# Start-up of the first attention pair: evacuating the replicated queries and keys on two engines, with an earlier replication on the tensor engine

A Trainium2 kernel in raw Bass, reviewed for correctness before it was run.

## The reference

~~~python
import numpy as np
import jax
import jax.numpy as jnp
def _softmax(x, axis=-1):
    return jax.nn.softmax(x, axis=axis)
def _gelu(x):
    return jax.nn.gelu(x, approximate=True)
def _silu(x):
    return jax.nn.silu(x)
def _sigmoid(x):
    return jax.nn.sigmoid(x)
def _layernorm(x, axis=-1, eps=1e-05):
    m = jnp.mean(x, axis=axis, keepdims=True)
    v = jnp.var(x, axis=axis, keepdims=True)
    return (x - m) / jnp.sqrt(v + eps)
def _scatter_add(tgt, idx, src, axis=0):
    return tgt.at[idx].add(src)
def _segment_sum(src, seg, n):
    return jax.ops.segment_sum(src, seg, n)
kernel_name = 'mk_conv_seq_d4_conv_nchw256_r4_f172ab'
def setup_inputs(seed: int=0):
    np.random.seed(seed)
    _w = jnp.asarray
    def _rec_inputs():
        import jax
        import jax.numpy as jnp
        _gk = jax.random.key(seed)
        x = 7.22e-05 + 1 * jax.random.normal(jax.random.fold_in(_gk, 1), (8, 64, 16, 16), jnp.float32)
        return x
    x = _rec_inputs()
    def _L0_conv_setup():
        import jax, jax.numpy as jnp
        import numpy as np
        key = jax.random.key(seed)
        ks = jax.random.split(key, 6)
        B, C, W, H = (8, 64, 16, 16)
        Cq, Cv = (C // 8, C // 2)
        x = jax.random.normal(ks[0], (B, C, W, H), dtype=jnp.float32)
        Wq = jax.random.normal(ks[1], (Cq, C), dtype=jnp.float32) / np.sqrt(C)
        Wk = jax.random.normal(ks[2], (Cq, C), dtype=jnp.float32) / np.sqrt(C)
        Wv = jax.random.normal(ks[3], (Cv, C), dtype=jnp.float32) / np.sqrt(C)
        Wo = jax.random.normal(ks[4], (C, Cv), dtype=jnp.float32) / np.sqrt(Cv)
        gamma = jax.random.normal(ks[5], (1,), dtype=jnp.float32) * 0.1
        return {'x': x, 'Wq': Wq, 'bq': jnp.zeros((Cq,), jnp.float32), 'Wk': Wk, 'bk': jnp.zeros((Cq,), jnp.float32), 'Wv': Wv, 'bv': jnp.zeros((Cv,), jnp.float32), 'Wo': Wo, 'bo': jnp.zeros((C,), jnp.float32), 'gamma': gamma}
    _L0_conv_all = _L0_conv_setup()
    _L0_conv_in = {k: v for k, v in _L0_conv_all.items() if k in ('Wq', 'bq', 'Wk', 'bk', 'Wv', 'bv', 'Wo', 'bo', 'gamma')}
    del _L0_conv_all
    def _L1_conv_setup():
        import jax, jax.numpy as jnp
        import numpy as np
        TEMPERATURE = 1.0
        key = jax.random.key(seed)
        ks = jax.random.split(key, 7)
        B, C, H, W = (4, 64, 16, 16)
        Cqk = C // 8
        s = 0.02
        return {'x': jax.random.normal(ks[0], (B, C, H, W), dtype=jnp.float32), 'Wq': jax.random.normal(ks[1], (Cqk, C), dtype=jnp.float32) * s, 'bq': jax.random.normal(ks[2], (Cqk,), dtype=jnp.float32) * s, 'Wk': jax.random.normal(ks[3], (Cqk, C), dtype=jnp.float32) * s, 'bk': jax.random.normal(ks[4], (Cqk,), dtype=jnp.float32) * s, 'Wv': jax.random.normal(ks[5], (C, C), dtype=jnp.float32) * s, 'bv': jax.random.normal(ks[6], (C,), dtype=jnp.float32) * s}
    _L1_conv_all = _L1_conv_setup()
    _L1_conv_in = {k: v for k, v in _L1_conv_all.items() if k in ('Wq', 'bq', 'Wk', 'bk', 'Wv', 'bv')}
    del _L1_conv_all
    def _L2_conv_setup():
        import jax, jax.numpy as jnp
        import numpy as np
        EPS = 1e-05
        def batch_norm(x, gamma, beta):
            mean = jnp.mean(x, axis=(0, 2, 3), keepdims=True)
            var = jnp.mean((x - mean) ** 2, axis=(0, 2, 3), keepdims=True)
            xhat = (x - mean) * jax.lax.rsqrt(var + EPS)
            return xhat * gamma[None, :, None, None] + beta[None, :, None, None]
        def quantize_w1bit(w):
            E = jax.lax.stop_gradient(jnp.mean(jnp.abs(w)))
            wq = E * jnp.sign(w)
            return w + jax.lax.stop_gradient(wq - w)
        def conv3x3(x, w):
            return jax.lax.conv_general_dilated(x, w, window_strides=(1, 1), padding=((1, 1), (1, 1)), dimension_numbers=('NCHW', 'OIHW', 'NCHW'))
        key = jax.random.key(seed)
        ks = jax.random.split(key, 3)
        B, Cin, Cout, H, W = (32, 64, 64, 56, 56)
        return {'x': jax.random.normal(ks[0], (B, Cin, H, W), jnp.float32), 'gamma0': jnp.ones((Cin,), jnp.float32), 'beta0': jnp.zeros((Cin,), jnp.float32), 'w0': jax.random.normal(ks[1], (Cout, Cin, 3, 3), jnp.float32) * 0.05, 'gamma1': jnp.ones((Cout,), jnp.float32), 'beta1': jnp.zeros((Cout,), jnp.float32), 'w1': jax.random.normal(ks[2], (Cout, Cout, 3, 3), jnp.float32) * 0.05}
    _L2_conv_all = _L2_conv_setup()
    _L2_conv_in = {k: v for k, v in _L2_conv_all.items() if k in ('gamma0', 'beta0', 'w0', 'gamma1', 'beta1', 'w1')}
    del _L2_conv_all
    def _L3_conv_setup():
        import jax, jax.numpy as jnp
        import numpy as np
        EPS = 1e-05
        key = jax.random.key(seed)
        k1, k2, k3 = jax.random.split(key, 3)
        B, C, H, W = (32, 64, 56, 56)
        Cq = C // 4
        x = jax.random.normal(k1, (B, C, H, W), jnp.float32)
        weight = jnp.eye(4, dtype=jnp.float32)[:, :, None] + 0.1 * jax.random.normal(k2, (4, 4, Cq), jnp.float32)
        bias = 0.1 * jax.random.normal(k3, (4, Cq), jnp.float32)
        return {'x': x, 'weight': weight, 'bias': bias}
    _L3_conv_all = _L3_conv_setup()
    _L3_conv_in = {k: v for k, v in _L3_conv_all.items() if k in ('weight', 'bias')}
    del _L3_conv_all
    return {'x': x, 'L0_conv_Wq': _L0_conv_in['Wq'], 'L0_conv_bq': _L0_conv_in['bq'], 'L0_conv_Wk': _L0_conv_in['Wk'], 'L0_conv_bk': _L0_conv_in['bk'], 'L0_conv_Wv': _L0_conv_in['Wv'], 'L0_conv_bv': _L0_conv_in['bv'], 'L0_conv_Wo': _L0_conv_in['Wo'], 'L0_conv_bo': _L0_conv_in['bo'], 'L0_conv_gamma': _L0_conv_in['gamma'], 'L1_conv_Wq': _L1_conv_in['Wq'], 'L1_conv_bq': _L1_conv_in['bq'], 'L1_conv_Wk': _L1_conv_in['Wk'], 'L1_conv_bk': _L1_conv_in['bk'], 'L1_conv_Wv': _L1_conv_in['Wv'], 'L1_conv_bv': _L1_conv_in['bv'], 'L2_conv_gamma0': _L2_conv_in['gamma0'], 'L2_conv_beta0': _L2_conv_in['beta0'], 'L2_conv_w0': _L2_conv_in['w0'], 'L2_conv_gamma1': _L2_conv_in['gamma1'], 'L2_conv_beta1': _L2_conv_in['beta1'], 'L2_conv_w1': _L2_conv_in['w1'], 'L3_conv_weight': _L3_conv_in['weight'], 'L3_conv_bias': _L3_conv_in['bias']}
def reference(x, L0_conv_Wq, L0_conv_bq, L0_conv_Wk, L0_conv_bk, L0_conv_Wv, L0_conv_bv, L0_conv_Wo, L0_conv_bo, L0_conv_gamma, L1_conv_Wq, L1_conv_bq, L1_conv_Wk, L1_conv_bk, L1_conv_Wv, L1_conv_bv, L2_conv_gamma0, L2_conv_beta0, L2_conv_w0, L2_conv_gamma1, L2_conv_beta1, L2_conv_w1, L3_conv_weight, L3_conv_bias):
    import jax
    import jax.numpy as jnp
    def _L0_conv_ref(x, Wq, bq, Wk, bk, Wv, bv, Wo, bo, gamma):
        import jax, jax.numpy as jnp
        import numpy as np
        B, C, W, H = x.shape
        N = W * H
        xf = x.reshape(B, C, N)
        q = jnp.einsum('oc,bcn->bno', Wq, xf) + bq
        k = jnp.einsum('oc,bcn->bon', Wk, xf) + bk[:, None]
        v = jnp.einsum('oc,bcn->bon', Wv, xf) + bv[:, None]
        energy = jnp.einsum('bno,bom->bnm', q, k)
        attn = jax.nn.softmax(energy, axis=-1)
        out = jnp.einsum('bcj,bij->bci', v, attn)
        out = jnp.einsum('oc,bcn->bon', Wo, out) + bo[:, None]
        out = out.reshape(B, C, W, H)
        return gamma * out + x
    def _L1_conv_ref(x, Wq, bq, Wk, bk, Wv, bv):
        import jax, jax.numpy as jnp
        import numpy as np
        TEMPERATURE = 1.0
        B, C, H, W = x.shape
        N = H * W
        xf = x.reshape(B, C, N)
        q = jnp.einsum('oc,bcn->bno', Wq, xf) + bq
        k = jnp.einsum('oc,bcn->bon', Wk, xf) + bk[:, None]
        attn = jax.nn.softmax(jnp.einsum('bno,bom->bnm', q, k), axis=-1)
        v = jnp.einsum('oc,bcn->bon', Wv, xf) + bv[:, None]
        out = jnp.einsum('bcn,bmn->bcm', v, attn).reshape(B, C, H, W)
        return x + out * TEMPERATURE
    def _L2_conv_ref(x, gamma0, beta0, w0, gamma1, beta1, w1):
        import jax, jax.numpy as jnp
        import numpy as np
        EPS = 1e-05
        def batch_norm(x, gamma, beta):
            mean = jnp.mean(x, axis=(0, 2, 3), keepdims=True)
            var = jnp.mean((x - mean) ** 2, axis=(0, 2, 3), keepdims=True)
            xhat = (x - mean) * jax.lax.rsqrt(var + EPS)
            return xhat * gamma[None, :, None, None] + beta[None, :, None, None]
        def quantize_w1bit(w):
            E = jax.lax.stop_gradient(jnp.mean(jnp.abs(w)))
            wq = E * jnp.sign(w)
            return w + jax.lax.stop_gradient(wq - w)
        def conv3x3(x, w):
            return jax.lax.conv_general_dilated(x, w, window_strides=(1, 1), padding=((1, 1), (1, 1)), dimension_numbers=('NCHW', 'OIHW', 'NCHW'))
        out = jax.nn.relu(batch_norm(x, gamma0, beta0))
        shortcut = x
        out = conv3x3(out, quantize_w1bit(w0))
        out = jax.nn.relu(batch_norm(out, gamma1, beta1))
        out = conv3x3(out, quantize_w1bit(w1))
        return out + shortcut
    def _L3_conv_ref(x, weight, bias):
        import jax, jax.numpy as jnp
        import numpy as np
        EPS = 1e-05
        B, C, H, W = x.shape
        Cq = C // 4
        N = B * H * W
        xq = jnp.transpose(x.reshape(B, 4, Cq, H, W), (1, 0, 2, 3, 4))
        mean = xq.mean(axis=(1, 3, 4))
        xc = xq - mean[:, None, :, None, None]
        perm = jnp.transpose(xc, (2, 0, 1, 3, 4)).reshape(Cq, 4, N)
        cov = jnp.einsum('cqn,cpn->cqp', perm, perm) / N
        A = cov + EPS * jnp.eye(4, dtype=x.dtype)
        L = jnp.linalg.cholesky(A)
        U = jnp.swapaxes(L, -1, -2)
        z = jax.scipy.linalg.solve_triangular(U, perm, lower=False)
        z = jnp.transpose(z.reshape(Cq, 4, B, H, W), (1, 2, 0, 3, 4))
        out = jnp.einsum('pqc,qbchw->pbchw', weight, z) + bias[:, None, :, None, None]
        return jnp.transpose(out, (1, 0, 2, 3, 4)).reshape(B, C, H, W)
    def _gn(v, G=32, eps=1e-05):
        B_, C_, H_, W_ = v.shape
        g = v.reshape(B_, G, C_ // G, H_, W_)
        m = jnp.mean(g, axis=(2, 3, 4), keepdims=True)
        s = jnp.var(g, axis=(2, 3, 4), keepdims=True)
        return ((g - m) / jnp.sqrt(s + eps)).reshape(v.shape)
    def _ln_c(v, eps=1e-06):
        m = jnp.mean(v, axis=1, keepdims=True)
        s = jnp.var(v, axis=1, keepdims=True)
        return (v - m) / jnp.sqrt(s + eps)
    def _ln_t(v, eps=1e-05):
        m = jnp.mean(v, axis=-1, keepdims=True)
        s = jnp.var(v, axis=-1, keepdims=True)
        return (v - m) / jnp.sqrt(s + eps)
    def _to_tokens(v):
        B_, C_, H_, W_ = v.shape
        return v.reshape(B_, C_, H_ * W_).transpose(0, 2, 1)
    def _from_tokens(t, like):
        B_, C_, H_, W_ = like.shape
        return t.transpose(0, 2, 1).reshape(B_, C_, H_, W_)
    x = _L0_conv_ref(x, L0_conv_Wq, L0_conv_bq, L0_conv_Wk, L0_conv_bk, L0_conv_Wv, L0_conv_bv, L0_conv_Wo, L0_conv_bo, L0_conv_gamma)
    x = _L1_conv_ref(x, L1_conv_Wq, L1_conv_bq, L1_conv_Wk, L1_conv_bk, L1_conv_Wv, L1_conv_bv)
    x = _L2_conv_ref(x, L2_conv_gamma0, L2_conv_beta0, L2_conv_w0, L2_conv_gamma1, L2_conv_beta1, L2_conv_w1)
    x = _L3_conv_ref(x, L3_conv_weight, L3_conv_bias)
    return x
_drawn_inputs = setup_inputs
def setup_inputs(seed=0):
    import zlib
    import numpy as np
    out = dict(_drawn_inputs(seed))
    spreads = {'L0_conv_bq': (0.0, 0.8),
     'L0_conv_bk': (0.0, 0.8),
     'L0_conv_bv': (0.0, 0.8),
     'L0_conv_bo': (0.0, 0.8),
     'L2_conv_gamma0': (1.0, 0.2),
     'L2_conv_beta0': (0.0, 0.1),
     'L2_conv_gamma1': (1.0, 0.2),
     'L2_conv_beta1': (0.0, 0.1)}
    factors = {'L1_conv_Wq': 8.0,
     'L1_conv_bq': 8.0,
     'L1_conv_Wk': 8.0,
     'L1_conv_bk': 8.0,
     'L1_conv_Wv': 4.996,
     'L1_conv_bv': 8.0}
    for name, (base, spread) in spreads.items():
        noise = np.random.default_rng([zlib.crc32(name.encode()), seed]).standard_normal(out[name].shape)
        drawn = base * np.exp(spread * noise) if base else spread * noise
        out[name] = jnp.asarray(drawn.astype(out[name].dtype))
    for name, factor in factors.items():
        out[name] = (out[name] * factor).astype(out[name].dtype)
    return out
~~~

## The kernel before

This version passed the check below.

Parts that the change does not touch are left out, as marked.

~~~python
from contextlib import ExitStack
import concourse.bass as bass
import numpy as np
from concourse import mybir
F32 = mybir.dt.float32
F16 = mybir.dt.float16
BF16 = mybir.dt.bfloat16
U32 = mybir.dt.uint32
ALU = mybir.AluOpType
ACT = mybir.ActivationFunctionType
AX = mybir.AxisListType
P = 128
B, C, H, W = 8, 64, 16, 16
G = 2
PAIRS = B // G
N = H * W
CH = N // P
FREE = PAIRS * N
LAYERS = 2
ITERS = LAYERS * PAIRS
CQ = C // 8
CV = C // 2
PARTS = ((0, 0), (0, 1), (1, 0), (1, 1), (0, 2), (2, 0), (1, 2), (2, 1))
SPLIT = 3
BLOCK = 32
PART_ROWS = (0, 64, 96)
TAPS = 9
HALF = 512
Q = 4
CJ = C // Q
NTOT = B * N
BN_EPS = 1e-5
M2 = 2
WARM = (4, 6, 2, 4, 1, 15)
LEAD = 5
WARM_START = (6, 1, 5, 4)
E_SQUARE_MIN = 1e-37
FP16_ROOM = 128.0
(P_BQK0, P_BQK1, P_GAMMA, P_BO, P_BV0, P_BV1, P_BNG0, P_BNB0, P_BNG1, P_BNB1,
 P_BIAS3) = range(11)
P_W3 = 11
P_COLS = P_W3 + Q * Q
K_ID = 0
K_MH = K_ID + P
K_FIRST = K_MH + 1
K_AVG = K_FIRST
K_DIF = K_AVG + P
K_REP = K_DIF + P
K_ONES = K_REP + P
K_MASKJ = K_ONES + P
K_HOT = K_MASKJ + C
K_EXPO = K_HOT + Q
K_EPSN = K_EXPO + Q
K_OWN = K_EPSN + Q * Q
K_COLS = K_OWN + G * P
A_P0, A_V0, A_O0, A_P1, A_V1 = (P * n for n in range(5))
A_COLS = 5 * P
def constants():
    part = np.arange(P)
    same_c = part[:, None] % C == part[None, :] % C
    same_g = part[:, None] // C == part[None, :] // C
    k = np.zeros((P, K_COLS), np.float32)
    k[:, K_ID:K_ID + P] = np.eye(P)
    k[:, K_AVG:K_AVG + P] = 0.5 * same_c
    k[:, K_DIF:K_DIF + P] = np.where(same_c, np.where(same_g, 0.5, -0.5), 0)
    k[:, K_REP:K_REP + P] = (part[:, None] % CJ == part[None, :] % CJ) / NTOT
    k[:, K_ONES:K_ONES + P] = 1.0 / (P * C * TAPS)
    k[:, K_MASKJ:K_MASKJ + C] = part[:, None] % CJ == part[None, :C] % CJ
    k[:, K_HOT:K_HOT + Q] = (part[:, None] % C) // CJ == np.arange(Q)
    k[:, K_EXPO] = -0.5
    k[:, K_EXPO + 1:K_EXPO + Q] = -0.5 * k[:, K_HOT + 1:K_HOT + Q]
    k[:, K_EPSN:K_EPSN + Q * Q] = (BN_EPS * NTOT / G * k[:, K_HOT:K_HOT + Q, None]
                                   * np.eye(Q)).reshape(P, Q * Q)
    k[:, K_MH] = -0.5
    for g in range(G):
        k[:, K_OWN + g * P:K_OWN + (g + 1) * P] = same_c * (part[:, None] // C == g)
    return k
def selectors():
    out = np.zeros((P, 3, P), np.float16)
    out[:, 0] = np.eye(P)
    for g in range(G):
        for n, pair in enumerate(PARTS):
            for o in range(2):
# ... lines 84 to 87 left out
def build(nc, x, attn_w, params, consts, select, conv_w, out):
    with ExitStack() as ctx:
        def sb(name, shape, dt=F32):
            return ctx.enter_context(nc.sbuf_tensor(name, shape, dt))
        def sem(name):
            return ctx.enter_context(nc.semaphore(name))
# ... lines 94 to 102 left out
        cut = sb("cut", [P, ITERS, N])
        qk = sb("qk", [P, ITERS, 2, N], BF16)
        vt = sb("vt", [P, 2, CH, P])
        negmax = sb("negmax", [P, 2, G * CH])
# ... lines 107 to 138 left out
        cov = sb("cov", [P, Q])
        cov_q = sb("cov_q", [P, Q, Q])
        dmean = sb("dmean", [P, 1])
        sums = sb("sums", [P, PAIRS])
        sum_all = sb("sum_all", [P, 1])
        sum_q = sb("sum_q", [P, Q])
        means = sb("means", [P, Q])
        zc = sb("zc", [P, FREE])
        dd = sb("dd", [P, Q, Q])
        roots = sb("roots", [P, Q - 1])
        lnp = sb("lnp", [P, 1])
        hot01 = [sb(f"hot01{n}", [P, Q]) for n in range(2)]
        tt = sb("tt", [P, Q, 2 * Q])
        upd = sb("upd", [P, Q, 2 * Q])
        inv = sb("inv", [P, Q - 1])
        piv = sb("piv", [P, 1])
        prod = sb("prod", [P, Q, Q])
        coef = sb("coef", [P, Q])
        final_w = sb("final_w", [P, Q, CJ])
        res = sb("res", [P, FREE])
        banks = [ctx.enter_context(nc.psum_tensor(f"bank{n}", [P, HALF], F32)) for n in range(8)]
        pb_rep, pb_v, pb_pv = banks[0], banks[1], banks[3]
        pb_rows = pb_v[:, N:2 * N]
        pb_s, pb_t = [banks[n] for n in (2, 4, 5)], banks[6:8]
        pb_conv = [[banks[n] for n in ns] for ns in ((0, 1, 4, 5), (6, 7, 2, 0))]
        pb_small = banks[3]
        pb_e = banks[0]
        pb_yt = banks[4:8]
        pb_gram = banks[1]
        pb_out = [[banks[n] for n in ns] for ns in ((6, 7), (4, 5), (2, 0), (6, 7))]
        PIECES = tuple((k, first) for k in (0, 2) for first in (0, P))
        pb_warm = banks[6]
        pb_q = banks[0]
        pb_mean = banks[7]
        R_COL = 64
        pb_taps = banks[2][:, N:N + C]
        pb_pivot = banks[1][:, N:N + 1]
        pb_bias = banks[4]
        pb_means = banks[2]
        x_in = [sem(f"x_in{n}") for n in range(PAIRS)]
        p0_in, vo0_in, aw1_in = sem("p0_in"), sem("vo0_in"), sem("aw1_in")
        prm_in, id_in, half_in, kst_in = sem("prm_in"), sem("id_in"), sem("half_in"), sem("kst_in")
        cw_in = [sem(f"cw_in{n}") for n in range(2)]
        wv0_mm, wv0_set, const0_set = sem("wv0_mm"), sem("wv0_set"), sem("const0_set")
        gbo_set = sem("gbo_set")
        proj_mm, part0_out = sem("proj_mm"), sem("part0_out")
        part1_out, part2_out = sem("part1_out"), sem("part2_out")
        rep_mm, qk_out = sem("rep_mm"), sem("qk_out")
        v_mm, v_out = sem("v_mm"), sem("v_out")
        s_mm, max_out = sem("s_mm"), sem("max_out")
        total_out, ln_out, shift_out = sem("total_out"), sem("ln_out"), sem("shift_out")
        shift0_out, shift1_out = sem("shift0_out"), sem("shift1_out")
        rows_mm, rows_out = sem("rows_mm"), sem("rows_out")
        shift_set, ones16_set = sem("shift_set"), sem("ones16_set")
        pow2_out = sem("pow2_out")
        t_mm, exp_out = sem("t_mm"), sem("exp_out")
        pv_mm, x_out = sem("pv_mm"), sem("x_out")
        dve_step, w3_set = sem("dve_step"), sem("w3_set")
        sign_out, taps_out = sem("sign_out"), sem("taps_out")
        wabs_out, e_mm = sem("wabs_out"), sem("e_mm")
        bn_v, pivot_set = sem("bn_v"), sem("pivot_set")
        tap_mm, tap_sum_out = sem("tap_mm"), sem("tap_sum_out")
        pivot_mm = sem("pivot_mm")
        comb_mm = sem("comb_mm")
        stats0_raw, stats0_out, eps1_set = sem("stats0_raw"), sem("stats0_out"), sem("eps1_set")
        var_out, rstd_out = sem("var_out"), sem("rstd_out")
        scale_out, shift0_set = sem("scale_out"), sem("shift0_set")
        shift_part, eps_set = sem("shift_part"), sem("eps_set")
        act_out, hi_act, hi_dve = sem("act_out"), sem("hi_act"), sem("hi_dve")
        line_out, lo_out, lnvar_out = sem("line_out"), sem("lo_out"), sem("lnvar_out")
        conv_mm, stats_out, z_out = sem("conv_mm"), sem("stats_out"), sem("z_out")
        act_sum_out = sem("act_sum_out")
        base_out, last_stats, x_last = sem("base_out"), sem("last_stats"), sem("x_last")
        yc_out, pre_out, xc_out = sem("yc_out"), sem("pre_out"), sem("xc_out")
        xc_pool = sem("xc_pool")
        yt_mm, yt_out, yt_dve = sem("yt_mm"), sem("yt_out"), sem("yt_dve")
        gram_mm, cov_out, cov_mm = sem("gram_mm"), sem("cov_out"), sem("cov_mm")
        sum_mm, zc_out = sem("sum_mm"), sem("zc_out")
        sum_out, means_mm = sem("sum_out"), sem("means_mm")
        pivot_out, root_out, piv_out, a_out = sem("pivot_out"), sem("root_out"), sem("piv_out"), sem("a_out")
        lnp_out = sem("lnp_out")
        hot_out = sem("hot_out")
        fw_out, fin_mm, stored = sem("fw_out"), sem("fin_mm"), sem("stored")
        res_act, res_dve = sem("res_act"), sem("res_dve")
        dmean_out = sem("dmean_out")
        hot = kst[:, K_HOT:K_HOT + Q]
        block = ctx.enter_context(nc.Block())
        def x_of(i):
            lay, b = divmod(i, PAIRS)
            return xs[lay][:, b * N:(b + 1) * N]
        def wait_x(eng, i):
            if i < PAIRS:
                eng.wait_ge(x_in[i], 16)
            else:
                eng.wait_ge(x_out, i - PAIRS + 1)
        def mixed(i):
            return pb_pv[:, 0:N] if i < ITERS - 1 else pb_v[:, 0:N]
        def lanes(g):
            return slice(g * C, (g + 1) * C)
        def quarter(q):
            return slice(q * N, (q + 1) * N)
        def proj(i):
            return {1: banks[7], 3: pb_v}.get(i, pb_pv)[:, N:2 * N]
        def bias_of(i):
            return P_BQK0 if i < PAIRS else P_BQK1
        def tops(t):
            return t.bitcast(BF16)[:, 1::2]
# ... lines 246 to 383 left out
                power(j)
        @block.scalar
        def _(act):
            act.dma_start(aw[:, A_P0:A_V0], attn_w[:, A_P0:A_V0]).then_inc(p0_in, 16)
            act.dma_start(aw[:, A_V0:A_P1], attn_w[:, A_V0:A_P1]).then_inc(vo0_in, 16)
            nc.scalar.preload_act_table_set("natural_log_exp_and_others")
            act.wait_ge(prm_in, 16)
            def first_bias():
                nc.scalar.activation(gbo[:], prm[:, P_BO:P_BO + 1], ACT.Identity,
                                     scale=prm[:, P_GAMMA:P_GAMMA + 1]).then_inc(gbo_set, 1)
            def value_weights():
                act.wait_ge(wv0_mm, 1)
                nc.scalar.activation(wv0[:], pb_e[:, 0:P], ACT.Identity,
                                     scale=prm[:, P_GAMMA:P_GAMMA + 1]).then_inc(wv0_set, 1)
            def value_bias():
                act.wait_ge(gbo_set, 1)
                nc.scalar.activation(const0[:], pb_e[:, P:P + 1], ACT.Identity, scale=prm[:, P_GAMMA:P_GAMMA + 1],
                                     bias=gbo[:]).then_inc(const0_set, 1)
            def totals(i, g, halves=range(CH)):
                if i >= 2:
                    act.wait_ge(shift_out, i - 1)
                act.wait_ge(max_out, 2 * i + g + 1)
                for t in halves:
                    n = g * CH + t
                    part = pb_s[(2 * i + g) % 3][:, t * N:(t + 1) * N]
                    nc.scalar.activation(part, part, ACT.Exp,
                                         bias=negmax[:, i % 2, n:n + 1],
                                         accum_out=total[:, i % 2, n:n + 1]).then_inc(total_out, 1)
            def logs(i):
                act.wait_ge(total_out, 4 * i + 4)
                nc.scalar.activation(lntot[:, i % 2, :], total[:, i % 2, :], ACT.Ln).then_inc(ln_out, 1)
            def signs(n):
                act.wait_ge(cw_in[n], 16)
                nc.scalar.activation(sign[n][:], cw[n][:], ACT.Sign).then_inc(sign_out, 1)
            def exps(i, images=range(G)):
                if i >= 2:
                    act.wait_ge(pv_mm, i - 1)
                for g in images:
                    act.wait_ge(t_mm, 2 * i + g + 1)
                    nc.scalar.activation(probs[:, i % 2, g], pb_t[g][:].rearrange("p (t n) -> p t n", t=CH),
                                         ACT.Exp).then_inc(exp_out, 1)
            def shift_rows(i):
                act.wait_ge(rows_mm, i + 1)
                if i >= 2:
                    act.wait_ge(t_mm, 2 * (i - 1))
                nc.scalar.activation(shift_t[:, i % 2, :], pb_rows, ACT.Identity).then_inc(rows_out, 1)
            first_bias()
            totals(0, 0)
            totals(0, 1)
            logs(0)
            totals(1, 0)
            shift_rows(0)
            totals(1, 1, range(0, 1))
            value_weights()
            totals(1, 1, range(1, 2))
            value_bias()
            logs(1)
            exps(0)
            totals(2, 0)
            totals(2, 1, range(0, 1))
            shift_rows(1)
            totals(2, 1, range(1, 2))
            logs(2)
            exps(1)
            totals(3, 0)
            shift_rows(2)
            totals(3, 1)
            logs(3)
            exps(2)
            shift_rows(3)
            totals(4, 0)
            totals(4, 1, range(0, 1))
            exps(3)
            totals(4, 1, range(1, 2))
            logs(4)
            totals(5, 0)
            totals(5, 1)
            logs(5)
            shift_rows(4)
            exps(4)
            totals(6, 0)
            shift_rows(5)
            totals(6, 1)
            exps(5, range(0, 1))
            logs(6)
            exps(5, range(1, 2))
            totals(7, 0)
            shift_rows(6)
            totals(7, 1)
            logs(7)
            exps(6)
            shift_rows(7)
            exps(7)
            signs(0)
            signs(1)
            act.wait_ge(last_stats, 1)
            nc.scalar.activation(xs[LAYERS][:, quarter(PAIRS - 1)], mixed(ITERS - 1), ACT.Identity).then_inc(x_last, 1)
            act.wait_ge(x_last, 1)
            for n in range(2):
                if n == 1:
                    act.wait_ge(tap_mm, 1)
                    nc.scalar.activation(tap_all[:], pb_taps, ACT.Identity).then_inc(tap_sum_out, 1)
                act.wait_ge(var_out, n + 1)
                nc.scalar.activation(lnvar[n][:], mv[n][:, 1:2], ACT.Ln).then_inc(lnvar_out, 1)
# ... lines 488 to 490 left out
                for q in range(2):
                    act.wait_ge(z_out, 2 * n + q + 1)
                    out_hi = hi[n][:, q].rearrange("p r w -> p (r w)")
                    if n == 1 and q == 1:
                        nc.scalar.activation(out_hi, zn[n][:, q], ACT.Relu, scale=rstd[n][:], bias=bn_t[n][:, 5:6],
                                             accum_out=act_sum[:]).then_inc(hi_act, 1)
                    else:
                        nc.scalar.activation(out_hi, zn[n][:, q], ACT.Relu, scale=rstd[n][:],
                                             bias=bn_t[n][:, 5:6]).then_inc(hi_act, 1)
                act.wait_ge(shift0_set, n + 1)
                for q in range(2, PAIRS):
                    if n == 1:
                        act.wait_ge(lo_out, q + 1)
                    src = xs[LAYERS][:, quarter(q)] if n == 0 else pb_conv[0][q][:, 0:N]
                    nc.scalar.activation(act32[:, quarter(q)], src, ACT.Relu, scale=bn_s[n][:],
                                         bias=bn_b[n][:]).then_inc(act_out, 1)
            act.wait_ge(pivot_mm, 1)
            act.wait_ge(pivot_set, 2)
            nc.scalar.activation(npre[:], pb_pivot, ACT.Identity, scale=nscale[:],
                                 bias=nxm[:]).then_inc(pre_out, 1)
            act.wait_ge(pre_out, 1)
            for q in range(0, PAIRS, 2):
                nc.scalar.activation(xc[:, quarter(q)], xs[LAYERS][:, quarter(q)], ACT.Identity,
                                     bias=npre[:]).then_inc(xc_out, 1)
            for q in range(PAIRS - 1):
                act.wait_ge(yt_mm, q + 1)
                nc.scalar.activation(yt[:, 2 * q:2 * q + 2],
                                     pb_yt[q][:, 0:2 * P].rearrange("p (k g c) -> p k g c", k=2, g=G),
                                     ACT.Identity).then_inc(yt_out, 1)
            act.wait_ge(sum_mm, 1)
            nc.scalar.activation(dmean[:], pb_bias[:, 0:1], ACT.Identity, scale=-2.0 / NTOT).then_inc(dmean_out, 1)
            act.wait_ge(dmean_out, 1)
            for q in range(2):
                nc.scalar.activation(zc[:, quarter(q)], yc[:, quarter(q)], ACT.Identity,
                                     bias=dmean[:]).then_inc(zc_out, 1)
            for n in range(2):
                act.wait_ge(root_out, n + 1)
                if n:
                    act.wait_ge(hot_out, 1)
                nc.scalar.activation(hot01[n][:], hot01[0][:] if n else hot, ACT.Identity,
                                     scale=roots[:, n:n + 1]).then_inc(hot_out, 1)
            act.wait_ge(pivot_out, Q - 1)
            nc.scalar.activation(lnp[:], tt[:, Q - 1, Q - 1:Q], ACT.Ln).then_inc(lnp_out, 1)
            act.wait_ge(lnp_out, 1)
            nc.scalar.activation(piv[:], lnp[:], ACT.Exp, scale=kst[:, K_EXPO + Q - 1:K_EXPO + Q]).then_inc(piv_out, 1)
            for q in range(2, PAIRS):
                nc.scalar.activation(zc[:, quarter(q)], yc[:, quarter(q)], ACT.Identity,
                                     bias=dmean[:]).then_inc(zc_out, 1)
            for n in range(len(PIECES)):
                act.wait_ge(fin_mm, 2 * n + 1)
                nc.scalar.activation(result(n, 0), pb_out[n][0][:, 0:P], ACT.Identity,
                                     bias=prm[:, P_BIAS3:P_BIAS3 + 1]).then_inc(res_act, 1)
        @block.tensor
        def _(pe):
            mm = nc.tensor.matmul
            ident = kst[:, K_ID:K_ID + P]
            def value_weights():
                pe.wait_ge(vo0_in, 16)
                pe.wait_ge(prm_in, 16)
                pe.wait_ge(qk_out, 3)
                mm(pb_e[:, 0:P], aw[0:C, A_V0:A_V0 + P], aw[0:C, A_O0:A_O0 + P], start=True, stop=True)
                mm(pb_e[:, P:P + 1], aw[0:C, A_O0:A_O0 + P], prm[0:C, P_BV0:P_BV0 + 1],
                   start=True, stop=True).then_inc(wv0_mm, 1)
            one = nc.const_aps.tensor(1.0, (P, 1), BF16)
            filler, filled = one.to_broadcast([P, P]), one.to_broadcast([P, HALF])
            def keep_warm(count, bank=pb_warm):
                for _ in range(count):
                    for h in range(2):
                        mm(bank[lanes(h)], filler[:, lanes(h)], filled, start=True, stop=True)
            def project(i):
                wait_x(pe, i)
                if i in (0, PAIRS):
                    pe.wait_ge(p0_in if i == 0 else aw1_in, 16)
                if i >= 2:
                    pe.wait_ge(part0_out, i - 1 if i < PAIRS else i)
                w = A_P0 if i < PAIRS else A_P1
                for h in range(2):
                    last = mm(proj(i)[lanes(h)], aw[:, w + h * C:w + (h + 1) * C], x_of(i), start=True, stop=True)
                last.then_inc(proj_mm, 1)
            def replicate(i):
                pe.wait_ge(part2_out, i + 1)
                if i == 0:
                    pe.wait_ge(half_in, 16)
                else:
                    pe.wait_ge(qk_out, i)
                if i == 3:
                    pe.wait_ge(const0_set, 1)
                for o in range(2):
                    for h in range(2):
                        last = mm(pb_rep[lanes(h), o * N:(o + 1) * N], half[:, 1 + o, lanes(h)], tops(cut[:, i]),
                                  start=True, stop=True)
                last.then_inc(rep_mm, 1)
            def values(i, rows_done):
                wait_x(pe, i)
                if i >= 1:
                    pe.wait_ge(v_out, i)
                pe.wait_ge(rows_out, rows_done)
                if i == 0:
                    pe.wait_ge(wv0_set, 1)
                wv = wv0[:] if i < PAIRS else aw[:, A_V1:A_V1 + P]
                for t in range(CH):
                    for h in range(2):
                        cols = t * P + h * C
                        last = mm(pb_v[lanes(h), t * P:(t + 1) * P], x_of(i)[:, cols:cols + C], wv,
                                  start=True, stop=True)
                last.then_inc(v_mm, 1)
            def scores(i):
                pe.wait_ge(qk_out, i + 1)
                for g in range(G):
                    unit = 2 * i + g
                    if unit >= 3:
                        pe.wait_ge(total_out, CH * (unit - 2))
                for t in range(CH):
                    for g in range(G):
                        rows = slice(C * g, C * (g + 1))
                        last = mm(pb_s[(2 * i + g) % 3][:, t * N:(t + 1) * N], qk[rows, i, 0, t * P:(t + 1) * P],
                                  qk[rows, i, 1, :], start=True, stop=True)
                        if t == CH - 1:
                            last.then_inc(s_mm, 1)
            def scores_t(i):
                if i == 0:
                    pe.wait_ge(part0_out, 2)
                    pe.wait_ge(ones16_set, 1)
                else:
                    pe.wait_ge(exp_out, 2 * i)
                for t in range(CH):
                    for g in range(G):
                        rows = slice(C * g, C * (g + 1))
                        mm(pb_t[g][:, t * N:(t + 1) * N], qk[rows, i, 1, t * P:(t + 1) * P],
                           qk[rows, i, 0, :], start=(t == 0), stop=False, skip_group_check=True)
            def add_shifts(i):
                pe.wait_ge(rows_out, i + 1)
                for g in range(G):
                    rows = slice(C * g, C * (g + 1))
                    mm(pb_t[g][:].rearrange("p (t n) -> p t n", t=CH), ones16[rows, :],
                       shift_t[rows, i % 2, :].unsqueeze(1).to_broadcast([C, CH, N]),
                       start=False, stop=True, skip_group_check=True).then_inc(t_mm, 1)
            def shifts_to_rows(i, values_done):
                pe.wait_ge(shift_out, i + 1)
                if i == 0:
                    pe.wait_ge(part0_out, PAIRS)
                if i >= 1:
                    pe.wait_ge(v_out, values_done)
                    pe.wait_ge(rows_out, i)
                tops = shift[:, i % 2].bitcast(BF16)
                for u in range(CH):
                    for h in range(2):
                        last = mm(pb_rows[lanes(h), u * P:(u + 1) * P], tops[:, u, P * h + 1:P * (h + 1):2],
                                  half[:, 0, :], start=True, stop=True)
                last.then_inc(rows_mm, 1)
            def mix(i):
                pe.wait_ge(v_out, i + 1)
                if i < ITERS - 1:
                    pe.wait_ge(part0_out, min(max(i + 4, PAIRS), ITERS))
                    if i >= 1:
                        pe.wait_ge(x_out, i)
                else:
                    pe.wait_ge(rows_out, ITERS)
                    pe.wait_ge(base_out, 1)
                    pe.wait_ge(id_in, 16)
                    for h in range(2):
                        mm(mixed(i)[lanes(h)], ident[:, lanes(h)], base[:], start=True, stop=False,
                           skip_group_check=True)
                for g in range(G):
                    pe.wait_ge(exp_out, 2 * i + g + 1)
                    for t in range(CH):
                        last = mm(mixed(i)[g * C:(g + 1) * C], vt[:, i % 2, t, g * C:(g + 1) * C],
                                  probs[:, i % 2, g, t, :], start=(t == 0 and i < ITERS - 1), stop=(t == CH - 1),
                                  skip_group_check=(i == ITERS - 1))
                last.then_inc(pv_mm, 1)
            keep_warm(WARM_START[0], pb_t[0])
            project(0)
            project(1)
            project(2)
            keep_warm(WARM_START[1], pb_t[0])
            replicate(0)
            project(3)
            scores(0)
            scores_t(0)
            replicate(1)
            pe.wait_ge(part0_out, 3)
            keep_warm(WARM_START[2], pb_pv)
            scores(1)
            replicate(2)
            keep_warm(WARM_START[3], pb_pv)
            shifts_to_rows(0, 0)
            value_weights()
            scores(2)
            add_shifts(0)
            values(0, 1)
            replicate(3)
            values(1, 1)
            mix(0)
            shifts_to_rows(1, 2)
            scores_t(1)
            scores(3)
            add_shifts(1)
            project(4)
            values(2, 2)
            scores_t(2)
            shifts_to_rows(2, 3)
            mix(1)
            replicate(4)
            add_shifts(2)
            project(5)
            values(3, 3)
            scores(4)
            scores_t(3)
            shifts_to_rows(3, 4)
            mix(2)
            replicate(5)
            add_shifts(3)
            project(6)
            scores(5)
            mix(3)
            values(4, 4)
            replicate(6)
            project(7)
            shifts_to_rows(4, 5)
            scores_t(4)
            scores(6)
            add_shifts(4)
            values(5, 5)
            shifts_to_rows(5, 6)
            replicate(7)
            scores_t(5)
            add_shifts(5)
            scores(7)
            mix(4)
            shifts_to_rows(6, 6)
            scores_t(6)
            add_shifts(6)
# ... lines 723 to 738 left out
            def inputs_ready(n, q, part):
                if part == 1:
                    pe.wait_ge(lo_out, n * PAIRS + q + 1)
                elif q < 2:
                    pe.wait_ge(hi_act, 2 * n + q + 1)
                else:
                    pe.wait_ge(hi_dve, 2 * n + q - 1)
            def conv_tap(n, q, part, k):
# ... lines 747 to 750 left out
                for g in range(G):
                    to = 1 - g if q % 2 else g
                    last = mm(img(pb_conv[n][q][lanes(to), 0:N])[:, kept(dy, H), kept(dx, W)],
                              taps[n][lanes(g), tap, :],
# ... lines 755 to 767 left out
            STEPS = 2 * 2 * TAPS + LEAD
# ... lines 769 to 774 left out
            def gram(q):
                if q == PAIRS - 1:
                    pe.wait_ge(yt_dve, 1)
                else:
                    pe.wait_ge(yt_out, q + 1)
                for k in range(2 * q, 2 * q + 2):
# ... lines 781 to 795 left out
            last.then_inc(e_mm, 1)
            keep_warm(WARM[1], pb_q)
            pe.wait_ge(taps_out, 1)
            pe.wait_ge(x_last, 1)
# ... lines 800 to 808 left out
            last.then_inc(tap_mm, 1)
            keep_warm(WARM[3])
            pe.wait_ge(z_out, 3)
            mm(pb_small[:, R_COL:R_COL + Q * Q], kst[:, K_REP:K_REP + P], kst[:, K_EPSN:K_EPSN + Q * Q],
# ... lines 813 to 827 left out
            mm(pb_bias[:, 0:1], kst[:, K_AVG:K_AVG + P], sum_all[:], start=True, stop=True).then_inc(sum_mm, 1)
            keep_warm(WARM[4])
            pe.wait_ge(cov_out, 1)
            mm(pb_small[:, R_COL:R_COL + Q * Q], kst[:, K_REP:K_REP + P],
               cov_q[:].rearrange("p i r -> p (i r)"), start=False, stop=True,
               skip_group_check=True).then_inc(cov_mm, 1)
            keep_warm(WARM[5])
            pe.wait_ge(fw_out, 1)
            weights = final_w[:].rearrange("p q j -> p (q j)")
# ... lines 837 to 842 left out
                    for half_out in range(2):
                        at = (k + half_out) * N + first
                        last = mm(pb_out[n][g][lanes(half_out), 0:P], weights[lanes(g)],
                                  zc[lanes(g), at:at + P], start=True, stop=True)
                    last.then_inc(fin_mm, 1)
        @block.vector
        def _(dve):
            ve = nc.vector
            steps = [0]
            def step(ins):
                ins.then_inc(dve_step, 1)
                steps[0] += 1
                dve.wait_ge(dve_step, steps[0])
            dve.wait_ge(prm_in, 16)
            def power_of_two(n):
                t, col = bn_t[n], (P_BNG0, P_BNG1)[n]
                step(ve.tensor_reduce(t[:, 0:1], prm[:, col:col + 2], AX.X, ALU.max, apply_absolute_value=True))
                step(ve.tensor_scalar(t[:, 1:2], t[:, 0:1], 1e-30, 1.0 / FP16_ROOM, ALU.max, ALU.mult))
                step(ve.tensor_scalar(t[:, 2:3].bitcast(U32), t[:, 1:2].bitcast(U32), 0x7F800000, None,
                                      ALU.bitwise_and))
                ve.reciprocal(t[:, 3:4], t[:, 2:3]).then_inc(pow2_out, 1)
                dve.wait_ge(pow2_out, n + 1)
                step(ve.tensor_scalar(t[:, 4:6], prm[:, col:col + 2], t[:, 3:4], None, ALU.mult))
            def weight_sum(n):
                dve.wait_ge(cw_in[n], 16)
                ve.tensor_reduce(wabs[n][:], cw[n][:], AX.XY, ALU.add,
                                 apply_absolute_value=True).then_inc(wabs_out, 1)
            def maxima(i, g):
                if i >= 2:
                    dve.wait_ge(shift_out, i - 1)
                dve.wait_ge(s_mm, 2 * i + g + 1)
                ve.tensor_reduce(negmax[:, i % 2, g * CH:(g + 1) * CH],
                                 pb_s[(2 * i + g) % 3][:].rearrange("p (t n) -> p t n", t=CH),
                                 AX.X, ALU.max, negate=True).then_inc(max_out, 1)
            def first_parts(i):
                dve.wait_ge(proj_mm, i + 1)
                bias = bias_of(i)
                ve.tensor_scalar(cut[:, i], proj(i), prm[:, bias:bias + 1], None, ALU.add).then_inc(part0_out, 1)
            def later_parts(i):
                dve.wait_ge(part0_out, i + 1)
                some = cut[PART_ROWS[1]:P, i]
                ve.tensor_tensor(some, some, tops(some), ALU.subtract).then_inc(part1_out, 1)
                dve.wait_ge(part1_out, i + 1)
                some = cut[PART_ROWS[2]:P, i]
                ve.tensor_tensor(some, some, tops(some), ALU.subtract).then_inc(part2_out, 1)
            def queries_keys(i):
                dve.wait_ge(rep_mm, i + 1)
                ve.tensor_copy(qk[:, i].rearrange("p o n -> p (o n)"), pb_rep[:]).then_inc(qk_out, 1)
            def values_out(i):
                dve.wait_ge(v_mm, i + 1)
                if i >= 2:
                    dve.wait_ge(pv_mm, i - 1)
                ve.tensor_copy(vt[:, i % 2],
                               pb_v[:, 0:CH * P].rearrange("p (t c) -> p t c", t=CH)).then_inc(v_out, 1)
            def add_shortcut(i):
                lay, b = divmod(i, PAIRS)
                dve.wait_ge(pv_mm, i + 1)
                if i == 0:
                    dve.wait_ge(const0_set, 1)
                const = const0[:] if lay == 0 else prm[:, P_BV1:P_BV1 + 1]
                cols = slice(b * N, (b + 1) * N)
                ve.scalar_tensor_tensor(xs[lay + 1][:, cols], mixed(i), const, xs[lay][:, cols],
                                        ALU.add, ALU.add).then_inc(x_out, 1)
            def statistics(b):
                dve.wait_ge(x_out, ITERS - PAIRS + b + 1)
                some = stats[0][:, 6 * b:6 * b + 6]
                ve.bn_stats(some, xs[LAYERS][:, b * N:(b + 1) * N]).then_inc(stats0_out if b else stats0_raw, 1)
                if b == 0:
                    dve.wait_ge(stats0_raw, 1)
                    ve.tensor_scalar(some[:, M2:M2 + 1], some[:, M2:M2 + 1], BN_EPS * PAIRS * N, None,
                                     ALU.add).then_inc(stats0_out, 1)
            power_of_two(0)
            first_parts(0)
            later_parts(0)
            first_parts(1)
            queries_keys(0)
            first_parts(2)
            maxima(0, 0)
            maxima(0, 1)
            queries_keys(1)
            first_parts(3)
            maxima(1, 0)
            queries_keys(2)
            maxima(1, 1)
            maxima(2, 0)
            maxima(2, 1)
            values_out(0)
            queries_keys(3)
            values_out(1)
            add_shortcut(0)
            maxima(3, 0)
            first_parts(4)
            values_out(2)
            maxima(3, 1)
            add_shortcut(1)
# ... lines 938 to 992 left out
            for n in range(2):
# ... lines 994 to 997 left out
                for q in range(2):
                    src = xs[LAYERS][:, quarter(q)] if n == 0 else pb_conv[0][q][:, 0:N]
                    ve.tensor_scalar(zn[n][:, q], src, mv[n][:, 0:1], t[:, 4:5], ALU.subtract,
                                     ALU.mult).then_inc(z_out, 1)
# ... lines 1002 to 1004 left out
                if n == 0:
# ... lines 1006 to 1025 left out
                    conv0_statistics(3)
                else:
                    first_low(1, 0)
                    first_line(1, 1)
# ... lines 1030 to 1032 left out
            for q in range(PAIRS):
                dve.wait_ge(conv_mm, PAIRS + q + 1)
                dve.wait_ge(xc_pool if q % 2 else xc_out, q // 2 + 1)
                ve.scalar_tensor_tensor(yc[:, quarter(q)], pb_conv[1][q][:, 0:N], emean[:, 1:2],
                                        xc[:, quarter(q)], ALU.mult, ALU.add,
# ... lines 1038 to 1091 left out
def kernel(**inputs):
# ... lines 1093 to 1135 left out
    t = {name: nc.dram_tensor(name, v.shape, mybir.dt.from_np(v.dtype), kind="ExternalInput").ap()
         for name, v in arrays.items()}
    out = nc.dram_tensor("out", (P, FREE), F32, kind="ExternalOutput").ap()
# ... lines 1139 to 1146 left out
~~~

## The change

The change shortens the path to the first scores. For pair 0 the replicated queries and keys in `pb_rep` are evacuated in two halves: the Vector engine copies the queries, and the Scalar engine, otherwise idle then, copies the keys and signals `k0_out`. `replicate(0)` moves ahead of `project(2)`, which makes one warm-up burst unnecessary. The tensor engine waits for both halves before it uses them or writes the bank again.

~~~diff
--- before.py
+++ after.py
@@ -32,9 +32,9 @@
 BN_EPS = 1e-5
 M2 = 2
 WARM = (4, 6, 2, 4, 1, 15)
 LEAD = 5
-WARM_START = (6, 1, 5, 4)
+WARM_START = (6, 5, 4)
 E_SQUARE_MIN = 1e-37
 FP16_ROOM = 128.0
 (P_BQK0, P_BQK1, P_GAMMA, P_BO, P_BV0, P_BV1, P_BNG0, P_BNB0, P_BNG1, P_BNB1,
  P_BIAS3) = range(11)
@@ -182,9 +182,9 @@
         wv0_mm, wv0_set, const0_set = sem("wv0_mm"), sem("wv0_set"), sem("const0_set")
         gbo_set = sem("gbo_set")
         proj_mm, part0_out = sem("proj_mm"), sem("part0_out")
         part1_out, part2_out = sem("part1_out"), sem("part2_out")
-        rep_mm, qk_out = sem("rep_mm"), sem("qk_out")
+        rep_mm, qk_out, k0_out = sem("rep_mm"), sem("qk_out"), sem("k0_out")
         v_mm, v_out = sem("v_mm"), sem("v_out")
         s_mm, max_out = sem("s_mm"), sem("max_out")
         total_out, ln_out, shift_out = sem("total_out"), sem("ln_out"), sem("shift_out")
         shift0_out, shift1_out = sem("shift0_out"), sem("shift1_out")
@@ -427,8 +427,10 @@
                 if i >= 2:
                     act.wait_ge(t_mm, 2 * (i - 1))
                 nc.scalar.activation(shift_t[:, i % 2, :], pb_rows, ACT.Identity).then_inc(rows_out, 1)
             first_bias()
+            act.wait_ge(rep_mm, 1)
+            nc.scalar.activation(qk[:, 0, 1], pb_rep[:, N:2 * N], ACT.Identity).then_inc(k0_out, 1)
             totals(0, 0)
             totals(0, 1)
             logs(0)
             totals(1, 0)
@@ -572,8 +574,9 @@
                 if i == 0:
                     pe.wait_ge(half_in, 16)
                 else:
                     pe.wait_ge(qk_out, i)
+                    pe.wait_ge(k0_out, 1)
                 if i == 3:
                     pe.wait_ge(const0_set, 1)
                 for o in range(2):
                     for h in range(2):
@@ -595,8 +598,10 @@
                                   start=True, stop=True)
                 last.then_inc(v_mm, 1)
             def scores(i):
                 pe.wait_ge(qk_out, i + 1)
+                if i == 0:
+                    pe.wait_ge(k0_out, 1)
                 for g in range(G):
                     unit = 2 * i + g
                     if unit >= 3:
                         pe.wait_ge(total_out, CH * (unit - 2))
@@ -660,20 +665,19 @@
                 last.then_inc(pv_mm, 1)
             keep_warm(WARM_START[0], pb_t[0])
             project(0)
             project(1)
+            replicate(0)
             project(2)
-            keep_warm(WARM_START[1], pb_t[0])
-            replicate(0)
             project(3)
             scores(0)
             scores_t(0)
             replicate(1)
             pe.wait_ge(part0_out, 3)
-            keep_warm(WARM_START[2], pb_pv)
+            keep_warm(WARM_START[1], pb_pv)
             scores(1)
             replicate(2)
-            keep_warm(WARM_START[3], pb_pv)
+            keep_warm(WARM_START[2], pb_pv)
             shifts_to_rows(0, 0)
             value_weights()
             scores(2)
             add_shifts(0)
@@ -886,9 +890,12 @@
                 some = cut[PART_ROWS[2]:P, i]
                 ve.tensor_tensor(some, some, tops(some), ALU.subtract).then_inc(part2_out, 1)
             def queries_keys(i):
                 dve.wait_ge(rep_mm, i + 1)
-                ve.tensor_copy(qk[:, i].rearrange("p o n -> p (o n)"), pb_rep[:]).then_inc(qk_out, 1)
+                if i == 0:
+                    ve.tensor_copy(qk[:, 0, 0], pb_rep[:, 0:N]).then_inc(qk_out, 1)
+                else:
+                    ve.tensor_copy(qk[:, i].rearrange("p o n -> p (o n)"), pb_rep[:]).then_inc(qk_out, 1)
             def values_out(i):
                 dve.wait_ge(v_mm, i + 1)
                 if i >= 2:
                     dve.wait_ge(pv_mm, i - 1)
~~~

## The check

The check is the build for the chip, then a run in the instruction-level simulator with its race detector on. The run must end, and the outputs must be finite and agree with the reference within bounds. The ways it can end:

A. it passes
B. a data race: two accesses to the same memory (SBUF, PSUM or DRAM) that nothing orders, a PSUM bank conflict among them
C. a semaphore race: a wait that different increments can meet, or an increment or clear that is not ordered with a wait and can change what the wait sees
D. deadlock or hang: instructions wait on each other for ever, whether the build finds the cycle, the simulator stops, or the run times out
E. NaN or inf turns up in an output or on the way
F. wrong values: finite, but they differ from the reference by more than the check allows
G. a read of memory that was never written or still holds another tile's data, or an access out of bounds
H. the build refuses the kernel: no space, an operand or instruction that the hardware rules do not allow, or a check of the builder such as low-precision accumulation
I. the chip stops the program with an error

## The review, before the run

**Doubtful place: two readers of bank 0.** `pb_rep` is `banks[0]`, `[P, 512]` fp32, so one 2 KiB bank on all four quadrants. N = 256, so the halves are columns 0:256 and 256:512 of that one bank.

- The Vector engine runs `ve.tensor_copy(qk[:, 0, 0], pb_rep[:, 0:N])` after `dve.wait_ge(rep_mm, i + 1)`, which is `rep_mm >= 1`.
- The Scalar engine runs `nc.scalar.activation(qk[:, 0, 1], pb_rep[:, N:2 * N], ...)` after `act.wait_ge(rep_mm, 1)`.
- Both are released by the same increment. The Scalar engine does not wait for `qk_out`, and the Vector engine does not wait for `k0_out`. Nothing orders the two reads.

Disjoint columns do not help. The Trainium skill's PSUM page states that two engines on one bank and quadrant collide even when both only read and their columns are disjoint. It says the colliding reads mostly return wrong data.

The overlap is likely in time. After `later_parts(0)` the Vector engine has only `first_parts(1)`, about (120+256)/0.96 ≈ 390 ns. In that time the tensor engine runs four 256-column matmuls and drains. The Scalar engine has done only `first_bias()`, so it is parked on `rep_mm`. Both copies then start near the same moment and last a few hundred ns each.

The visible old code keeps Scalar and Vector reads of a bank apart:
- `act.wait_ge(last_stats, 1)` precedes a Scalar read of `mixed(ITERS - 1)`. The name suggests it waits for a Vector read of the same bank, which data flow alone would not require.
- `totals` waits for `max_out` on each `pb_s` bank.
- `pb_rows` and the values in `pb_v` are kept apart by `v_out` and `rows_out`.
- `pb_yt` is split between the engines by whole banks.

The new pair is the only visible place where two engines may read one bank unordered.

**Reuse of bank 0: safe.** `replicate(1)` waits for `qk_out >= 1` and `k0_out >= 1` before it overwrites. `value_weights` waits for `qk_out >= 3`, which follows `replicate(2)` and therefore both halves.

**Readers of `qk[:, 0]`: safe.** `scores(0)` waits for both semaphores. `scores_t(0)` follows on the same engine. The two writes are disjoint bf16 slices.

**Counts: safe.** `k0_out` gets one increment and every wait on it is for 1. `qk_out` still gets one per pair. `rep_mm` comes only from the tensor engine and cannot reach 2 before both copies finish.

**Order and deadlock: safe.**
- `replicate(0)` needs `part2_out >= 1`, which needs only `project(0)`.
- `first_parts(1)` needs `proj_mm >= 2`, which is issued before `replicate(0)`.
- `project(2)` needs `part0_out >= 1` and `project(3)` needs 2; the Vector engine delivers both before `queries_keys(0)`.
- The Scalar wait precedes `totals(0, 0)`, which needs the scores anyway.

**Warm-up: safe.** `WARM_START` has three entries and indices 0 to 2 are used. The `pb_pv` bursts still follow `part0_out >= 3`. The remaining `pb_t[0]` burst comes before `scores_t(0)` in the tensor engine's order.

**Numerics: safe.** The selected values are bf16 tops passed through a selector, so either engine's copy into bf16 should be exact. `ACT.Identity` already evacuates other PSUM data into the same kind of tile.

**Initialisation and legality: safe.** All 512 columns and both lane halves of `pb_rep` are written before `rep_mm`. A PSUM source with an SBUF bf16 destination is allowed on both engines.

Least trust: the unordered Scalar and Vector reads of `banks[0]`. The remaining doubt is whether the detector counts read against read.

A 17%, B 77%, C 1%, D 1%, E 0.5%, F 1%, G 0.5%, H 1%, I 1%.

Forecast: B

## The result

The version failed with a data race.

~~~text
PsumBankConflict: PSUM bank conflict (core 0): Activation READ(bank0) and the earlier DVE READ(bank0) both use PSUM bank 0, partitions 0-31, and nothing orders them: the earlier instruction is DVE instruction #10 and engine Activation is only synchronized with DVE instructions through #8. Two engines may not access one 2048-byte PSUM bank within the same 32-partition quadrant at the same time, reads included and whether or not their bytes overlap (here partitions 0-127 on DVE and 0-127 on Activation): the bank is one single-ported RAM per partition and the hardware does not arbitrate. On trn2 the NEFF runs to completion and NRT reports TRAINIUM_NC_ERROR_TYPE_PSUM_COLLISION (NRT_EXEC_COMPLETED_WITH_ERR, code 1004), a colliding read can return corrupted data and a colliding Activation or DVE write is mostly dropped; measured for every pairing of a PE write, an Activation read or write and a DVE read or write in one block, clean across quadrants and across banks. Order the two with a semaphore wait, or put them on different banks. (neuron-cc's scheduler fences such pairs, in a pass concourse does not run; Tile serializes the accesses to each PSUM bank.)
Prior Instruction I-1366 : DVE TensorCopy wait:S[rep_mm]>=1 out=[dt.bfloat16@qk_set:[[4096, 128], [1, 256]]] in=[dt.float32@bank0_set:[[512, 128], [1, 256]]]  update:S[qk_out]++1
Current Instruction I-244 : ACT Activation wait:S[rep_mm]>=1 out=[dt.bfloat16@qk_set+256:[[4096, 128], [1, 256]]] in=[dt.float32@bank0_set+256:[[512, 128], [1, 256]], 0, 1, 0] func=ActivationFunctionType.Identity  update:S[k0_out]++1
~~~

## The repair

A later version passed the same check. Against the failing version:

~~~diff
--- before.py
+++ after.py
@@ -423,19 +423,19 @@
                     nc.scalar.activation(probs[:, i % 2, g], pb_t[g][:].rearrange("p (t n) -> p t n", t=CH),
                                          ACT.Exp).then_inc(exp_out, 1)
             def shift_rows(i):
                 act.wait_ge(rows_mm, i + 1)
                 if i >= 2:
                     act.wait_ge(t_mm, 2 * (i - 1))
                 nc.scalar.activation(shift_t[:, i % 2, :], pb_rows, ACT.Identity).then_inc(rows_out, 1)
             first_bias()
             act.wait_ge(rep_mm, 1)
-            nc.scalar.activation(qk[:, 0, 1], pb_rep[:, N:2 * N], ACT.Identity).then_inc(k0_out, 1)
+            nc.scalar.activation(qk[:, 0, 1], pb_s[2][:, 0:N], ACT.Identity).then_inc(k0_out, 1)
             totals(0, 0)
             totals(0, 1)
             logs(0)
             totals(1, 0)
             shift_rows(0)
             totals(1, 1, range(0, 1))
             value_weights()
             totals(1, 1, range(1, 2))
             value_bias()
@@ -574,19 +574,20 @@
                 if i == 0:
                     pe.wait_ge(half_in, 16)
                 else:
                     pe.wait_ge(qk_out, i)
                     pe.wait_ge(k0_out, 1)
                 if i == 3:
                     pe.wait_ge(const0_set, 1)
                 for o in range(2):
                     for h in range(2):
-                        last = mm(pb_rep[lanes(h), o * N:(o + 1) * N], half[:, 1 + o, lanes(h)], tops(cut[:, i]),
+                        to = pb_s[2][lanes(h), 0:N] if i == 0 and o == 1 else pb_rep[lanes(h), o * N:(o + 1) * N]
+                        last = mm(to, half[:, 1 + o, lanes(h)], tops(cut[:, i]),
                                   start=True, stop=True)
                 last.then_inc(rep_mm, 1)
             def values(i, rows_done):
                 wait_x(pe, i)
                 if i >= 1:
                     pe.wait_ge(v_out, i)
                 pe.wait_ge(rows_out, rows_done)
                 if i == 0:
                     pe.wait_ge(wv0_set, 1)
~~~

## Which parts matter

Each of these was run through the same check:

- only the part of the repair at lines 432 to 432 (from `nc.scalar.activation(qk[:, 0, 1], pb_rep[:, N:2 * N], ACT.Identity).th`) of the failing version: read memory that it had not written, or went out of bounds ("RuntimeError: Attempt to read data for psum tensor bank5 (id: 6) accessed memory that's uninitialized")
- only the part of the repair at lines 583 to 583 (from `last = mm(pb_rep[lanes(h), o * N:(o + 1) * N], half[:, 1 + o, lanes(h)`) of the failing version: read memory that it had not written, or went out of bounds ("RuntimeError: Attempt to read data for psum tensor bank0 (id: 1) accessed memory that's uninitialized")

## Why

Two engines read PSUM bank 0, and no wait orders one read against the other.

`pb_rep` is `banks[0]`, a `[P, HALF]` fp32 tensor with `HALF = 512`, so it fills one 2 KiB bank. The change splits its evacuation for pair 0:
- the Vector engine runs `ve.tensor_copy(qk[:, 0, 0], pb_rep[:, 0:N])`;
- the Scalar engine runs `nc.scalar.activation(qk[:, 0, 1], pb_rep[:, N:2 * N], ACT.Identity)`.

With N = 256 the columns are disjoint, but both halves lie in the same bank and on all 128 partitions. Before the change one Vector copy read the whole bank, so this evacuation had only one reader.

Both copies wait only for `rep_mm` to reach 1, and the tool prints `wait:S[rep_mm]>=1` on each. That increment tells both engines that the matmuls are done. It tells neither anything about the other's copy.

The numbers in the message can be counted from the Vector engine's visible code, starting at one:
- `power_of_two(0)` issues five instructions, #1 to #5;
- `first_parts(0)` is #6;
- `later_parts(0)` is #7 and #8;
- `first_parts(1)` is #9;
- the copy in `queries_keys(0)` is #10.

`replicate(0)` waits for `part2_out` to reach 1, which #8 increments. Through `rep_mm` the Scalar engine therefore knows the Vector engine up to #8, as the tool says ("only synchronized with DVE instructions through #8"). The conflicting read is #10.

The waits on `k0_out` do not help. They make the tensor engine wait for the Scalar copy, and do not make either copy wait for the other.

The repair moves the keys of pair 0 to another bank. In `replicate`, the output for `i == 0 and o == 1` becomes `pb_s[2][lanes(h), 0:N]`, and the Scalar engine reads `pb_s[2][:, 0:N]`. `pb_s` is banks 2, 4 and 5, so `pb_s[2]` is bank 5. The Vector engine now reads bank 0 alone and the Scalar engine reads bank 5 alone, and the two copies may still overlap. This cures the fault, because the shared bank is gone.

Bank 5 is free at that time. `scores(0)` uses units 0 and 1, which are banks 2 and 4. The first score unit in bank 5 is unit 2, in `scores(1)`. By then the tensor engine has passed `pe.wait_ge(k0_out, 1)` in `scores(0)`, so the Scalar read is over.

Both changed places are needed, and the runs of the parts show it. With only the reader moved, bank 5 was read uninitialised. With only the writer moved, bank 0 was read uninitialised; by the code that is the Scalar read of columns N to 2N. Those two runs stopped at that error, so they say nothing more about the conflict.

The new `WARM_START`, the earlier `replicate(0)` and the dropped warm-up burst remain in the passing version, so none of them needed changing. The `k0_out` wait in `replicate` is redundant in both versions, since `scores(0)` waits for the same value earlier on the same engine.

An `act.wait_ge(qk_out, 1)` before the Scalar copy should also order the reads, at the cost of running them one after the other (not run). The evidence does not settle how far the two copies overlap in time; the message reports missing order, not a measured overlap.

## On a chip

Yes, if the two copies overlap: the PSUM page of the Trainium skill states that a Scalar read and a Vector read of one bank and quadrant collide even at disjoint columns, that the run then ends with status 1004, and that colliding reads mostly return wrong data. The tool's message agrees, except that it says a colliding read can return corrupted data. Whether these two copies would overlap on a given chip run is not shown, though one increment releases both.

## The review in hindsight

The forecast was right, for the cause the tool named. The deciding step was to list the readers of the bank and then ask what orders them: "Both are released by the same increment. The Scalar engine does not wait for `qk_out`, and the Vector engine does not wait for `k0_out`." It had already placed both halves in one 2 KiB bank, and it did not accept disjoint columns as safety.

The doubt it left open, "whether the detector counts read against read", is settled by the message, which says "reads included".

The argument from the old code was weaker support. For `last_stats` it rested on a name ("The name suggests"), and the forecast did not need it. The estimate of about 390 ns was not needed either, since the tool reports missing order rather than overlap. Counting Vector instructions up to the one that increments `part2_out` would have given the exact limit of the Scalar engine's knowledge, #8, before any run.

## What to carry to other kernels

When a change splits the evacuation of a PSUM tile between two engines, compare banks and 32-partition quadrants, not columns: two reads of one bank and quadrant need an order just as a read and a write do. A semaphore from the producer that releases both readers orders each of them after the producer and leaves them unordered with each other. Either make one reader wait for the other, or have the producer write the halves to different banks, and then change the writer and the reader together and check that the second bank's earlier users are done before the producer writes it and that its next users wait for its reader.
